# A change to a kernel

A Trainium2 kernel in raw Bass. Each change is traced through the code before it is run; then its result is given, and at the end why.

## The inputs

From the reference program:

~~~python
kernel_name = 'mk_conv_seq_d1_conv_nchw512_r2_c1aab3'
_drawn_inputs = setup_inputs
def setup_inputs(seed: int=0):
    np.random.seed(seed)
    _w = jnp.asarray
    def _rec_inputs():
        import jax
        import jax.numpy as jnp
        _gk = jax.random.key(seed)
        x = 7.22e-05 + 1 * jax.random.normal(jax.random.fold_in(_gk, 1), (4, 256, 32, 32), jnp.float32)
        return x
    x = _rec_inputs()
    def _L0_conv_setup():
        import jax, jax.numpy as jnp
        import numpy as np
        C = 256
        CQK = C // 8
        key = jax.random.key(seed)
        ks = jax.random.split(key, 7)
        s = 0.02
        x = jax.random.normal(ks[0], (4, C, 32, 32), dtype=jnp.float32)
        Wq = jax.random.normal(ks[1], (CQK, C), dtype=jnp.float32) * s
        bq = jnp.zeros((CQK,), dtype=jnp.float32)
        Wk = jax.random.normal(ks[2], (CQK, C), dtype=jnp.float32) * s
        bk = jnp.zeros((CQK,), dtype=jnp.float32)
        Wv = jax.random.normal(ks[3], (C, C), dtype=jnp.float32) * s
        bv = jnp.zeros((C,), dtype=jnp.float32)
        return {'x': x, 'Wq': Wq, 'bq': bq, 'Wk': Wk, 'bk': bk, 'Wv': Wv, 'bv': bv}
    _L0_conv_all = _L0_conv_setup()
    _L0_conv_in = {k: v for k, v in _L0_conv_all.items() if k in ('Wq', 'bq', 'Wk', 'bk', 'Wv', 'bv')}
    del _L0_conv_all
    return {'x': x, 'L0_conv_Wq': _L0_conv_in['Wq'], 'L0_conv_bq': _L0_conv_in['bq'], 'L0_conv_Wk': _L0_conv_in['Wk'], 'L0_conv_bk': _L0_conv_in['bk'], 'L0_conv_Wv': _L0_conv_in['Wv'], 'L0_conv_bv': _L0_conv_in['bv']}
def setup_inputs(seed=0):
    import zlib
    import numpy as np
    out = dict(_drawn_inputs(seed))
    spreads = {'L0_conv_bq': (0.0, 0.8), 'L0_conv_bk': (0.0, 0.8), 'L0_conv_bv': (0.0, 0.1)}
    factors = {'L0_conv_Wq': 4.268, 'L0_conv_Wk': 4.042, 'L0_conv_Wv': 3.241}
    for name, (base, spread) in spreads.items():
        noise = np.random.default_rng([zlib.crc32(name.encode()), seed]).standard_normal(out[name].shape)
        drawn = base * np.exp(spread * noise) if base else spread * noise
        out[name] = jnp.asarray(drawn.astype(out[name].dtype))
    for name, factor in factors.items():
        out[name] = (out[name] * factor).astype(out[name].dtype)
    return out
~~~

## The kernel

This version passes the check below. Parts that the changes do not touch are left out, as marked.

~~~python
from contextlib import ExitStack
import concourse.bass as bass
from concourse import mybir
def nonlocal_attention(nc, x, small, wv_t, out):
    fp32 = mybir.dt.float32
    fp32r = mybir.dt.float32r
    ALU = mybir.AluOpType
    ACT = mybir.ActivationFunctionType
    AX = mybir.AxisListType
    P = 128
    BATCH, C, N = x.shape
    CQK = C // 8
    CT = C // P
    HALF = N // 2
    QUARTER = N // 4
    JT = N // P
    TH = JT // 2
    VT = HALF // C
    PER = 2 * JT
    TILES = BATCH * PER
    RING = 8
    AHEAD = 2
    SHIFT = 3 * CQK
    K_A = SHIFT
    K_B = SHIFT + 2
    DMA = 16
    HI, LO = 0, 1
    SQUARE = 32
    def cut_by_act(n):
        return n % PER in ((0, 1, 3, 6, 7, 8, 9, 11, 14) if n < PER else (0, 6, 8, 9, 11))
    def split_by_pool(n):
        return n % PER in ((1, 3, 8, 9, 11, 13) if n < PER else (0, 8, 9, 11, 13))
    S, QK, V = "scores", "project q, k", "project v"
    FRONT = {0: (S, 6, 0), 1: (S, 7, 0), 2: (QK, 0, 1), 3: (QK, 1, 1), 5: (V, 0, 1),
             6: (S, 0, 1), 7: (S, 1, 1), 8: (S, 2, 1), 9: (S, 3, 1), 11: (S, 4, 1),
             13: (S, 5, 1), 15: (V, 1, 1)}
    SLOT = {item[:2]: (n + 1) % 2 for n, item in enumerate(FRONT.values())}
    FIRST_FRONT = FRONT | {0: (S, 5, 0), 1: (S, 6, 0), 2: (S, 7, 0), 3: (QK, 0, 1), 4: (QK, 1, 1)}
    CUT_X = (8, 11, 12, 13)
    SPLIT_X = {9: (0,), 12: (1,), 13: (2,), 14: (3,)}
    EARLY = {9: (11, 12), 10: (13, 14), 11: (15,), 12: (), 13: ()}
    BLOCK = PER - 4
    x_v = x.rearrange("b (t p) n -> b p t n", p=P)
    out_v = out.rearrange("b (t p) n -> b p t n", p=P)
    ctx = ExitStack()
    with ctx:
        def sb(name, shape, dt=fp32):
            return ctx.enter_context(nc.sbuf_tensor(name, shape, dt))
        def sem(name):
            return ctx.enter_context(nc.semaphore(name))
        x_sb = sb("x_sb", [P, BATCH, CT, N])
        x_hi = sb("x_hi", [P, 2, CT, N], fp32r)
        x_lo = sb("x_lo", [P, 2, CT, N], fp32r)
        small_sb = sb("small_sb", [P, CT * 2 * CQK + 2 + CT])
        bias = small_sb[:, CT * 2 * CQK:CT * 2 * CQK + 2]
        bv_sb = small_sb[:, CT * 2 * CQK + 2:CT * 2 * CQK + 2 + CT]
        wqk_hi = sb("wqk_hi", [P, CT, P], fp32r)
        wqk_lo = sb("wqk_lo", [P, CT, P], fp32r)
        wqk_pair = sb("wqk_pair", [P, CT, P], fp32r)
        qk_rest = sb("qk_rest", [P, N])
        wv = sb("wv", [P, CT, C])
        wv_hi = sb("wv_hi", [P, CT, C], fp32r)
        wv_lo = sb("wv_lo", [P, CT, C], fp32r)
        idle = sb("idle", [P, QUARTER], mybir.dt.bfloat16)
        eye = sb("eye", [P, P])
        eye_r = sb("eye_r", [P, P], fp32r)
        qk_parts = sb("qk_parts", [P, N], fp32r)
        q_a = sb("q_a", [P, N], fp32r)
        k_a = sb("k_a", [P, N], fp32r)
        q_b = sb("q_b", [P, N], fp32r)
        k_b = sb("k_b", [P, N], fp32r)
        v_hi = sb("v_hi", [P, 2, JT, C], fp32r)
        v_lo = sb("v_lo", [P, 2, JT, C], fp32r)
        dump = sb("dump", [P, 2, N])
        negmax = sb("negmax", [P, JT])
        rowsum = sb("rowsum", [P, JT])
        logsum = sb("logsum", [P, JT])
        shift = sb("shift", [P, JT])
        shift_parts = sb("shift_parts", [P, JT, SQUARE], fp32r)
        shift_rows = sb("shift_rows", [P, 2, P])
        inv = sb("inv", [P, TH])
        inv_all = sb("inv_all", [P, HALF])
        undivided = sb("undivided", [P, CT, HALF])
        inv_row = nc.dram_tensor("inv_row", [HALF], fp32, kind="Internal").ap()
        w_full = sb("w_full", [P, RING, HALF])
        w_hi = sb("w_hi", [P, RING, HALF], fp32r)
        w_lo = sb("w_lo", [P, RING, HALF], fp32r)
        acc = ctx.enter_context(nc.psum_tensor("acc", [P, CT, HALF], fp32))
        st = ctx.enter_context(nc.psum_tensor("st", [P, 2, HALF], fp32))
        slot = [ctx.enter_context(nc.psum_tensor(f"slot{i}", [P, N], fp32)) for i in range(2)]
        x0_in = [sem(f"x0_in{c}") for c in range(CT)]
        x1_in = sem("x1_in")
        x_in = sem("x_in")
        small_in = sem("small_in")
        wv_in = sem("wv_in")
        idle_made = sem("idle_made")
        eye_made = sem("eye_made")
        eye_cut = sem("eye_cut")
        ones_put = sem("ones_put")
        wqk_cut = sem("wqk_cut")
        wqk_split = sem("wqk_split")
        pair_made = sem("pair_made")
        wv_cut = sem("wv_cut")
        wv_split = sem("wv_split")
        x0_cut = sem("x0_cut")
        x0_split = sem("x0_split")
        x1_cut = sem("x1_cut")
        x1_split = sem("x1_split")
        x_cut = sem("x_cut")
        x_split = sem("x_split")
        k_hi_put = sem("k_hi_put")
        k_lo_put = sem("k_lo_put")
        q_hi_put = sem("q_hi_put")
        q_lo_put = sem("q_lo_put")
        q_dup_put = sem("q_dup_put")
        q2_full_put = sem("q2_full_put")
        q2_hi_put = sem("q2_hi_put")
        q2_lo_put = sem("q2_lo_put")
        q2_dup_put = sem("q2_dup_put")
        qk_ready = sem("qk_ready")
        qk_cut_done = sem("qk_cut_done")
        qk_rested = sem("qk_rested")
        qk_split = sem("qk_split")
        qa_in = [sem("qa_in0"), sem("qa_in1")]
        ka_in = [sem("ka_in0"), sem("ka_in1")]
# ... lines 126 to 164 left out
        def cols(h):
            return slice(h * HALF, (h + 1) * HALF)
        def quarter(i):
            return slice(i * QUARTER, (i + 1) * QUARTER)
        def piece(i):
            return i // 2, cols(i % 2)
        Q_PARTS = (quarter(0), quarter(1), cols(1))
        def q_home(i):
            return qk_home(0, i // 2)[2 * CQK:3 * CQK, quarter(i) if i < 2 else cols(0)]
        def front(b, s):
            what, k, image = (FRONT if b else FIRST_FRONT).get(s, (None, 0, 0))
            return (what, k, image) if b + image < BATCH else (None, 0, 0)
        def flat(banks):
            return banks[:, :, :].rearrange("p i n -> p (i n)")
        FIRST_HOME = {0: flat(acc), 1: slot[0][:, :], 2: flat(st), 3: flat(acc),
                      4: slot[1][:, :], 5: slot[0][:, :], 6: slot[1][:, :], 7: slot[0][:, :]}
        FIRST_V = (slot[1][:, cols(1)], slot[1][:, cols(0)], slot[0][:, cols(0)], slot[0][:, cols(1)])
        def last_half(c):
            if c == 0:
                return ((slice(0, HALF), slot[0][:, 0:HALF]),)
            return (quarter(0), slot[1][:, 0:QUARTER]), (quarter(1), slot[1][:, HALF:HALF + QUARTER])
        LAST_PIECES = ((slice(0, QUARTER),), (slice(QUARTER, QUARTER + P), slice(QUARTER + P, HALF)))
        def st_home(n):
            if n in (TILES - 4, TILES - 3):
                return acc[:, n % 2, :]
            return st[:, n % 2, :]
        def s_home(b, t):
            return FIRST_HOME[t] if b == 0 else slot[SLOT[S, t]][:, :]
        def v_home(b, i):
            return FIRST_V[i] if b == 0 else slot[SLOT[V, i // 2]][:, cols(1 - i % 2)]
        def qk_home(b, h):
            return slot[SLOT[QK, h] if b else h][:, 0:HALF]
        def blocks(engine, dst, row, src_row, h, done):
            engine.dma_start(dst[row * CQK:(row + 1) * CQK, cols(h)].bitcast(fp32),
                             qk_parts[src_row * CQK:(src_row + 1) * CQK, cols(h)].bitcast(fp32)).then_inc(done, DMA)
        CUT_COUNT, SPLIT_COUNT = [], []
# ... lines 201 to 203 left out
        def wait_w_cut(engine, n):
            engine.wait_ge(w_cut_act if cut_by_act(n) else w_cut_dve, CUT_COUNT[n])
        def wait_w_split(engine, n):
            engine.wait_ge(w_split_pool if split_by_pool(n) else w_split_dve, SPLIT_COUNT[n])
        def wait_ring(engine, n):
            if n >= RING:
                engine.wait_ge(av_done, n - RING + 1)
        def send_rows(engine, b, h, parts=(HI, LO), done=None):
            engine.wait_ge(shift_turned, 2 * b + h)
            if b:
                engine.wait_ge(st_ready, PER * (b - 1) + JT * h + JT)
            for part in parts:
                engine.dma_start(
                    q_b[SHIFT + part:SHIFT + part + 1, cols(h)].bitcast(fp32).rearrange("o (q n) -> o q n", n=P),
                    shift_rows[part:P:SQUARE, h, :]).then_inc(done or row_in[h], DMA)
        def rows_in(b, h):
            return 2 * DMA * (b if h == 0 else b + 1)
        block = ctx.enter_context(nc.Block())
        @block.sync
        def _(sp):
            for c in range(CT):
                sp.dma_start(x_sb[:, 0, c, :], x_v[0, :, c, :]).then_inc(x0_in[c], DMA)
            sp.dma_start(wv[:, :, :], wv_t).then_inc(wv_in, DMA)
            sp.wait_ge(wv_in, DMA)
            sp.dma_start(x_sb[:, 1, :, :], x_v[1]).then_inc(x1_in, DMA)
            def first_stacks(b):
                sp.wait_ge(scores_ready, JT * b)
# ... lines 231 to 237 left out
                for h in range(2):
                    sp.wait_ge(qk_split, 2 * (b - 1) + h + 1)
                    blocks(sp, k_a, 1, 2, h, ka_in[h])
                    blocks(sp, q_a, 2, 3, h, qa_in[h])
            def second_stack(dst, src, h, done):
                sp.dma_start(dst[0:SHIFT, cols(h)].bitcast(fp32), src[0:SHIFT, cols(h)].bitcast(fp32)).then_inc(done, DMA)
            for h in range(2):
                sp.wait_ge(k_lo_put, h + 1)
# ... lines 246 to 253 left out
                second_stack(q_b, q_a, h, qb_in[h])
            sp.dma_start(x_sb[:, 2, :, :], x_v[2]).then_inc(x_in, DMA)
            sp.wait_ge(inv_ready, 1)
            sp.dma_start(inv_row.rearrange("(p t) -> p t", p=P), inv[:, :]).then_inc(inv_put, DMA)
            sp.wait_ge(x_in, DMA)
            sp.dma_start(x_sb[:, 3, :, :], x_v[3]).then_inc(x_in, DMA)
            sp.wait_ge(inv_put, DMA)
            sp.dma_start(inv_all[:, :], inv_row.rearrange("(o n) -> o n", o=1).broadcast_to([P, HALF])).then_inc(inv_in, DMA)
            def send(b, h):
                if b == 0 and h == 0:
                    sp.wait_ge(first_half_made, CT)
                sp.wait_ge(acc_read, 2 * (2 * b + h) + 2)
                sp.dma_start(out_v[b, :, :, cols(h)], x_sb[:, b, :, cols(h)]).then_inc(out_sent[h], DMA)
            for b in range(BATCH - 1):
                first_stacks(b + 1)
# ... lines 269 to 291 left out
            sp.wait_ge(acc_read, 4 * BATCH - 1)
            sp.dma_start(out_v[BATCH - 1, :, 0, cols(1)], x_sb[:, BATCH - 1, 0, cols(1)]).then_inc(out_sent[1], DMA)
            sp.wait_ge(acc_read, 4 * BATCH + 1)
            sp.dma_start(out_v[BATCH - 1, :, 1, N - QUARTER:N - P], x_sb[:, BATCH - 1, 1, N - QUARTER:N - P]).then_inc(out_sent[1], DMA)
            for h in range(2):
                sp.wait_ge(out_sent[h], DMA * (BATCH + h))
            sp.wait_ge(quarter_sent, 2 * DMA)
        @block.gpsimd
        def _(pool):
            nc.gpsimd.memset(eye[:, :], 0.0).then_inc(eye_made, 1)
            pool.wait_ge(eye_made, 1)
            nc.gpsimd.affine_select(out=eye[:, :], in_=eye[:, :], compare_op=ALU.not_equal, fill=1.0,
                                    base=0, pattern=[[-1, P]], channel_multiplier=1).then_inc(eye_made, 1)
            pool.wait_ge(eye_made, 2)
            nc.gpsimd.tensor_copy(eye_r[:, :], eye[:, :]).then_inc(eye_cut, 1)
            pool.wait_ge(eye_cut, 1)
            nc.gpsimd.memset(k_b[SHIFT:K_B, :].bitcast(fp32), 1.0).then_inc(ones_put, 1)
            pool.wait_ge(ones_put, 1)
            def put_q_dup(i):
                pool.wait_ge(q_hi_put, i + 1)
                nc.gpsimd.tensor_copy(q_a[0:CQK, Q_PARTS[i]],
                                      q_a[2 * CQK:3 * CQK, Q_PARTS[i]].bitcast(fp32)).then_inc(q_dup_put, 1)
            def split_q2():
                full, hi = qk_rest[2 * CQK:3 * CQK, cols(1)], q_a[2 * CQK:3 * CQK, cols(1)]
                pool.wait_ge(q2_full_put, 1)
                nc.gpsimd.tensor_copy(hi, full).then_inc(q2_hi_put, 1)
                pool.wait_ge(q2_hi_put, 1)
                nc.gpsimd.tensor_copy(q_a[0:CQK, cols(1)], hi.bitcast(fp32)).then_inc(q2_dup_put, 1)
                pool.wait_ge(q2_dup_put, 1)
                nc.gpsimd.tensor_tensor(q_a[CQK:2 * CQK, cols(1)], full, hi.bitcast(fp32),
                                        ALU.subtract).then_inc(q2_lo_put, 1)
            def second_blocks(b, h):
                pool.wait_ge(scores_ready, JT * b)
                pool.wait_ge(kb_in[h], DMA * b)
                pool.wait_ge(qb_in[h], DMA * b)
                pool.wait_ge(qk_cut_done, 2 * (b - 1) + h + 1)
                blocks(pool, k_a, 2, 0, h, k_dup_in[h])
                blocks(pool, q_a, 1, 1, h, q_dup_in[h])
            def split_w(n):
                if not split_by_pool(n):
                    return
                pool.wait_ge(exp_done, n + 1)
                wait_w_cut(pool, n)
                wait_ring(pool, n)
                r = n % RING
                nc.gpsimd.tensor_tensor(w_lo[:, r, :], w_full[:, r, :],
                                        w_hi[:, r, :].bitcast(fp32), ALU.subtract).then_inc(w_split_pool, 1)
            def cut_x1(i):
                if i == 0:
                    pool.wait_ge(x1_in, DMA)
                nc.gpsimd.tensor_copy(x_hi[:, 1, :, quarter(i)], x_sb[:, 1, :, quarter(i)]).then_inc(x1_cut, 1)
            def split_x1(i):
                pool.wait_ge(x1_cut, i + 1)
                nc.gpsimd.tensor_tensor(x_lo[:, 1, :, quarter(i)], x_sb[:, 1, :, quarter(i)],
                                        x_hi[:, 1, :, quarter(i)].bitcast(fp32), ALU.subtract).then_inc(x1_split, 1)
            for half, (parts, made) in enumerate(((wqk_hi, wqk_cut), (wqk_lo, wqk_split))):
                pool.wait_ge(made, 1)
                nc.gpsimd.tensor_copy(
                    wqk_pair[:, :, half * 2 * CQK:(half + 1) * 2 * CQK].rearrange("p c (g r) -> p c g r", g=2),
                    parts[:, :, :].bitcast(fp32).rearrange("p c (g d r) -> p c g d r", g=2, d=2)[:, :, :, 0, :],
                ).then_inc(pair_made, 1)
            pool.wait_ge(pair_made, 2)
            pool.wait_ge(wv_cut, 1)
            nc.gpsimd.tensor_tensor(wv_lo[:, :, :], wv[:, :, :], wv_hi[:, :, :].bitcast(fp32),
                                    ALU.subtract).then_inc(wv_split, 1)
            pool.wait_ge(wv_split, 1)
            put_q_dup(0)
            pool.wait_ge(q_dup_put, 1)
            put_q_dup(1)
            pool.wait_ge(q_dup_put, 2)
            split_q2()
            pool.wait_ge(q2_lo_put, 1)
            cut_x1(0)
            split_x1(0)
            pool.wait_ge(x1_split, 1)
            cut_x1(1)
            split_x1(1)
            pool.wait_ge(x1_split, 2)
            pool.wait_ge(shift_ready, 1)
            cut_x1(2)
            split_x1(2)
            pool.wait_ge(x1_split, 3)
            cut_x1(3)
            pool.wait_ge(x1_cut, 4)
            split_w(1)
# ... lines 377 to 381 left out
            for n in range(TH, TILES):
                b, more = n // PER, n // PER + 1 < BATCH
                if n % PER == JT:
                    send_rows(pool, b, 1, (HI, LO) if more else (LO,))
                    if more:
                        for h in range(2):
                            second_blocks(b + 1, h)
                if n == PER + JT:
                    pool.wait_ge(st_ready, n + 1)
                    pool.wait_ge(x0_biased, CT)
                    for c in range(CT):
                        nc.gpsimd.tensor_tensor(x_sb[:, 0, c, cols(0)], undivided[:, c, :], x_sb[:, 0, c, cols(0)],
                                                ALU.add).then_inc(first_half_made, 1)
                    pool.wait_ge(first_half_made, CT)
# ... lines 396 to 408 left out
        def _(act):
            act.dma_start(small_sb[:, :], small).then_inc(small_in, DMA)
            act.preload_act_table_set("natural_log_exp_and_others")
            for i in range(4):
                c, part = piece(i)
                act.wait_ge(x0_in[c], DMA)
                nc.scalar.activation(x_hi[:, 0, c, part], x_sb[:, 0, c, part], ACT.Copy).then_inc(x0_cut, 1)
            def cut_qk(b, h):
                act.wait_ge(qk_ready, 2 * b + h + 1)
                act.wait_ge(qb_in[h], DMA * b)
                act.wait_ge(kb_in[h], DMA * b)
                nc.scalar.activation(qk_parts[0:2 * CQK, cols(h)], qk_home(b, h)[0:2 * CQK, :],
                                     ACT.Identity, bias=bias[0:2 * CQK, 1:2]).then_inc(qk_cut_done, 1)
            def sum_exp(b, t):
                act.wait_ge(negmax_ready, JT * b + t + 1)
                if b == 0 and t in (2, 3):
                    act.wait_ge(rowsum_ready, t - 1)
                nc.scalar.activation(dump[:, t % 2, :], s_home(b, t), ACT.Exp,
                                     bias=negmax[:, t:t + 1], accum_out=rowsum[:, t:t + 1]).then_inc(rowsum_ready, 1)
            def log_sums(b, h):
                act.wait_ge(rowsum_ready, JT * b + TH * h + TH)
                nc.scalar.activation(logsum[:, TH * h:TH * h + TH], rowsum[:, TH * h:TH * h + TH],
                                     ACT.Ln).then_inc(logsum_ready, 1)
            def put_first_rows():
                act.wait_ge(row_ready, 1)
                nc.scalar.activation(q_b[SHIFT:K_B, cols(0)], st[0:2, 0, :], ACT.Copy).then_inc(row_put, 1)
            def add_bias(c):
                act.wait_ge(x0_split, 4)
                nc.scalar.activation(x_sb[:, 0, c, cols(0)], x_sb[:, 0, c, cols(0)],
                                     ACT.Identity, bias=bv_sb[:, c:c + 1]).then_inc(x0_biased, 1)
            def first_cut_v(i):
                act.wait_ge(v_ready, i + 1)
                nc.scalar.activation(v_hi[:, 0, VT * i:VT * i + VT, :],
                                     v_home(0, i).rearrange("p (j c) -> p j c", c=C), ACT.Copy).then_inc(v_cut, 1)
            def cut_v(b, i):
                act.wait_ge(v_ready, 4 * b + i + 1)
                if b > 1:
                    act.wait_ge(av_done, PER * (b - 1))
                nc.scalar.activation(v_hi[:, b % 2, VT * i:VT * i + VT, :],
                                     v_home(b, i).rearrange("p (j c) -> p j c", c=C), ACT.Copy).then_inc(v_cut, 1)
            def exp(n):
                r = n % RING
                act.wait_ge(st_ready, n + 1)
                if cut_by_act(n):
                    wait_ring(act, n)
                    nc.scalar.activation(w_hi[:, r, :], st_home(n), ACT.Exp).then_inc(w_cut_act, 1)
                if n >= RING:
                    wait_w_split(act, n - RING)
                nc.scalar.activation(w_full[:, r, :], st_home(n), ACT.Exp).then_inc(exp_done, 1)
            def cut_x(b, i):
                if i == 0:
                    act.wait_ge(x_in, DMA * (b - 1))
                    act.wait_ge(v_ready, 4 * (b - 1))
                nc.scalar.activation(x_hi[:, b % 2, :, quarter(i)], x_sb[:, b, :, quarter(i)],
                                     ACT.Copy).then_inc(x_cut, 1)
            def put_k_hi(h):
                act.wait_ge(qk_ready, h + 1)
                nc.scalar.activation(k_a[0:2 * CQK, cols(h)], qk_home(0, h)[0:2 * CQK, :],
                                     ACT.Identity, bias=bias[0:2 * CQK, 0:1]).then_inc(k_hi_put, 1)
            def put_q_hi():
                act.wait_ge(q_lo_put, 1)
                nc.scalar.activation(q_a[2 * CQK:3 * CQK, Q_PARTS[1]], q_home(1),
                                     ACT.Identity, bias=bias[2 * CQK:3 * CQK, 0:1]).then_inc(q_hi_put, 1)
            def put_q2_full():
                act.wait_ge(qk_ready, 2)
                nc.scalar.activation(qk_rest[2 * CQK:3 * CQK, cols(1)], q_home(2),
                                     ACT.Identity, bias=bias[2 * CQK:3 * CQK, 0:1]).then_inc(q2_full_put, 1)
            act.wait_ge(wv_in, DMA)
            nc.scalar.activation(wv_hi[:, :, :], wv[:, :, :], ACT.Copy).then_inc(wv_cut, 1)
            act.wait_ge(small_in, DMA)
            put_k_hi(0)
            put_k_hi(1)
# ... lines 481 to 497 left out
                    if s in CUT_X and b + 2 < BATCH:
                        cut_x(b + 2, CUT_X.index(s))
                    what, t, image = front(b, s - 1)
                    if what == S:
                        sum_exp(b + image, t)
                        if t % TH == TH - 1:
                            log_sums(b + image, t // TH)
                    what, k, image = front(b, s)
                    if what == QK:
                        cut_qk(b + 1, k)
                    if what == V:
                        for i in (2 * k, 2 * k + 1):
                            cut_v(b + 1, i)
            for b in range(BATCH):
                turn(b)
            act.wait_ge(acc_read, 4 * BATCH)
            act.dma_start(out_v[BATCH - 1, :, 1, quarter(2)], x_sb[:, BATCH - 1, 1, quarter(2)]).then_inc(quarter_sent, DMA)
            act.wait_ge(acc_read, 4 * BATCH + 2)
            act.dma_start(out_v[BATCH - 1, :, 1, N - P:N], x_sb[:, BATCH - 1, 1, N - P:N]).then_inc(quarter_sent, DMA)
        @block.vector
        def _(dve):
            nc.vector.memset(idle[:, :], 0.0).then_inc(idle_made, 1)
            nc.vector.memset(shift_parts[:, :, :].bitcast(fp32), 0.0).then_inc(zeros_put, 1)
            dve.wait_ge(small_in, DMA)
            def twice(w):
                return w[:, :, :].rearrange("p c (g d r) -> p (c g) d r", g=2, d=2)
            wqk = small_sb[:, 0:CT * 2 * CQK].rearrange("p (g o r) -> p g o r", o=1, r=CQK)
            wqk = wqk.broadcast_to([P, CT * 2, 2, CQK])
            nc.vector.tensor_copy(twice(wqk_hi), wqk).then_inc(wqk_cut, 1)
            dve.wait_ge(wqk_cut, 1)
            nc.vector.tensor_tensor(twice(wqk_lo), wqk, twice(wqk_hi).bitcast(fp32),
                                    ALU.subtract).then_inc(wqk_split, 1)
            for i in range(4):
                c, part = piece(i)
                dve.wait_ge(x0_cut, i + 1)
                nc.vector.tensor_tensor(x_lo[:, 0, c, part], x_sb[:, 0, c, part],
                                        x_hi[:, 0, c, part].bitcast(fp32), ALU.subtract).then_inc(x0_split, 1)
            def split_x(b, i):
                dve.wait_ge(x_cut, 4 * (b - 2) + i + 1)
                nc.vector.tensor_tensor(x_lo[:, b % 2, :, quarter(i)], x_sb[:, b, :, quarter(i)],
                                        x_hi[:, b % 2, :, quarter(i)].bitcast(fp32), ALU.subtract).then_inc(x_split, 1)
            def put_k_lo(h):
                dve.wait_ge(k_hi_put, h + 1)
                nc.vector.scalar_tensor_tensor(
                    out=k_a[2 * CQK:3 * CQK, cols(h)], in0=qk_home(0, h)[0:CQK, :], scalar=bias[0:CQK, 0:1],
                    in1=k_a[0:CQK, cols(h)].bitcast(fp32), op0=ALU.add, op1=ALU.subtract).then_inc(k_lo_put, 1)
            def put_q_lo(i):
                dve.wait_ge(q_hi_put, i + 1)
                nc.vector.scalar_tensor_tensor(
                    out=q_a[CQK:2 * CQK, Q_PARTS[i]], in0=q_home(i), scalar=bias[2 * CQK:3 * CQK, 0:1],
                    in1=q_a[2 * CQK:3 * CQK, Q_PARTS[i]].bitcast(fp32),
                    op0=ALU.add, op1=ALU.subtract).then_inc(q_lo_put, 1)
            def split_qk(b, h):
                dve.wait_ge(qk_cut_done, 2 * (b - 1) + h + 1)
                nc.vector.scalar_tensor_tensor(
                    out=qk_rest[2 * CQK:P, cols(h)], in0=qk_home(b, h)[0:2 * CQK, :],
                    scalar=bias[0:2 * CQK, 1:2], in1=qk_parts[0:2 * CQK, cols(h)].bitcast(fp32),
                    op0=ALU.add, op1=ALU.subtract).then_inc(qk_rested, 1)
            def add_rest(b, h):
                dve.wait_ge(qk_rested, 2 * (b - 1) + h + 1)
                nc.vector.tensor_tensor(qk_parts[2 * CQK:P, cols(h)], qk_home(b, h)[2 * CQK:P, :],
                                        qk_rest[2 * CQK:P, cols(h)], ALU.add).then_inc(qk_split, 1)
            def row_max(b, t):
                dve.wait_ge(scores_ready, JT * b + t + 1)
                nc.vector.tensor_reduce(out=negmax[:, t:t + 1], in_=s_home(b, t),
                                        op=ALU.max, axis=AX.X, negate=True).then_inc(negmax_ready, 1)
            def first_shifts():
                dve.wait_ge(zeros_put, 1)
                dve.wait_ge(negmax_ready, TH)
                nc.vector.tensor_copy(shift_parts[:, 0:TH, HI], negmax[:, 0:TH]).then_inc(shift_cut, 1)
                dve.wait_ge(shift_cut, 1)
                nc.vector.tensor_tensor(shift_parts[:, 0:TH, LO], negmax[:, 0:TH],
                                        shift_parts[:, 0:TH, HI].bitcast(fp32), ALU.subtract).then_inc(shift_ready, 1)
            def invert_sums():
                dve.wait_ge(rowsum_ready, TH)
                nc.vector.reciprocal(inv[:, :], rowsum[:, 0:TH]).then_inc(inv_ready, 1)
            def shifts(b, h):
                part = slice(TH * h, TH * h + TH)
                if b == 1 and h == 0:
                    dve.wait_ge(row_ready, 1)
                dve.wait_ge(logsum_ready, 2 * b + h)
                nc.vector.tensor_tensor(shift[:, part], negmax[:, part], logsum[:, part],
                                        ALU.subtract).then_inc(shift_full, 1)
                dve.wait_ge(shift_full, 2 * b + h)
                nc.vector.tensor_copy(shift_parts[:, part, HI], shift[:, part]).then_inc(shift_cut, 1)
                dve.wait_ge(shift_cut, 2 * b + h + 1)
                nc.vector.tensor_tensor(shift_parts[:, part, LO], shift[:, part],
                                        shift_parts[:, part, HI].bitcast(fp32), ALU.subtract).then_inc(shift_ready, 1)
            def first_cut_v(i):
                dve.wait_ge(v_ready, i + 1)
                nc.vector.tensor_copy(v_hi[:, 0, VT * i:VT * i + VT, :],
                                      v_home(0, i).rearrange("p (j c) -> p j c", c=C)).then_inc(v_cut_dve, 1)
            def turn_shifts(b, h):
                dve.wait_ge(shift_ready, 2 * b + h + 1)
                if b:
                    dve.wait_ge(row_in[h], rows_in(b - 1, h))
                nc.vector.transpose(shift_rows[:, h, :].rearrange("p (r t) -> p t r", t=TH),
                                    shift_parts[:, TH * h:TH * h + TH, :].bitcast(fp32)).then_inc(shift_turned, 1)
            def split_v(b, i):
                if b == 0 and i in (1, 2):
                    dve.wait_ge(v_cut_dve, i)
                else:
                    dve.wait_ge(v_cut, 4 * b + i - 1 if b else 1 + i // 2)
                nc.vector.tensor_tensor(v_lo[:, b % 2, VT * i:VT * i + VT, :],
                                        v_home(b, i).rearrange("p (j c) -> p j c", c=C),
                                        v_hi[:, b % 2, VT * i:VT * i + VT, :].bitcast(fp32), ALU.subtract).then_inc(v_split, 1)
            def cut_w(n):
                if cut_by_act(n):
                    return
                r = n % RING
                dve.wait_ge(exp_done, n + 1)
                wait_ring(dve, n)
                nc.vector.tensor_copy(w_hi[:, r, :], w_full[:, r, :]).then_inc(w_cut_dve, 1)
            def split_w(n):
                if split_by_pool(n):
                    return
                r = n % RING
                dve.wait_ge(exp_done, n + 1)
                wait_w_cut(dve, n)
                wait_ring(dve, n)
                nc.vector.tensor_tensor(w_lo[:, r, :], w_full[:, r, :],
                                        w_hi[:, r, :].bitcast(fp32), ALU.subtract).then_inc(w_split_dve, 1)
            def finish_last(i):
                if i == 0:
                    dve.wait_ge(third_quarter_ready, 1)
                else:
                    dve.wait_ge(av_done, TILES)
                for px in LAST_PIECES[i]:
                    part = slice(HALF + px.start, HALF + px.stop)
                    nc.vector.scalar_tensor_tensor(
                        out=x_sb[:, BATCH - 1, 1, part],
                        in0=last_half(1)[i][1][:, px.start - i * QUARTER:px.stop - i * QUARTER],
                        scalar=bv_sb[:, 1:2], in1=x_sb[:, BATCH - 1, 1, part],
                        op0=ALU.add, op1=ALU.add).then_inc(acc_read, 1)
            def finish(b, h, c):
# ... lines 633 to 641 left out
                if (b, h) == (0, 0):
                    nc.vector.tensor_copy(undivided[:, c, :], acc[:, c, :]).then_inc(acc_read, 1)
                    return
                nc.vector.scalar_tensor_tensor(out=x_sb[:, b, c, cols(h)], in0=last_half(0)[0][1] if last else acc[:, c, :],
                                               scalar=bv_sb[:, c:c + 1], in1=x_sb[:, b, c, cols(h)], op0=ALU.add, op1=ALU.add).then_inc(acc_read, 1)
            dve.wait_ge(qk_ready, 1)
            nc.vector.tensor_scalar(out=q_a[2 * CQK:3 * CQK, Q_PARTS[0]], in0=q_home(0),
# ... lines 649 to 716 left out
            for b in range(BATCH):
                turn(b)
        @block.tensor
        def _(pe):
            def group(dst, terms):
                for i, (lhs, rhs) in enumerate(terms):
                    last = nc.tensor.matmul(dst, lhs, rhs, start=(i == 0), stop=(i == len(terms) - 1))
                return last
            def project_qk(b, h):
                if b == 1:
                    pe.wait_ge(x1_split, 2 * h + 2)
                else:
                    pe.wait_ge(x_split, 4 * (b - 2) + 2 * h + 2)
                pe.wait_ge(rowsum_ready, JT * b - 1 + h)
                pe.wait_ge(pair_made, 2)
                def both_halves(c):
                    return nc.tensor.matmul(qk_home(b, h), wqk_pair[:, c, :], x_hi[:, b % 2, c, cols(h)],
                                            start=(c == 0), stop=(c == CT - 1))
                both_halves(0)
                for c in range(CT):
                    nc.tensor.matmul(qk_home(b, h)[0:2 * CQK, :], wqk_pair[:, c, 0:2 * CQK],
                                     x_lo[:, b % 2, c, cols(h)], start=False, stop=False)
                both_halves(CT - 1).then_inc(qk_ready, 1)
            def first_project_qk(i):
                c, part = piece(i)
                dst = qk_home(0, i % 2)
                if i == 0:
                    pe.wait_ge(wqk_cut, 1)
                pe.wait_ge(x0_cut, i + 1)
                nc.tensor.matmul(dst, wqk_hi[:, c, :], x_hi[:, 0, c, part], start=(c == 0), stop=False)
                if i == 0:
                    pe.wait_ge(wqk_split, 1)
                nc.tensor.matmul(dst, wqk_lo[:, c, :], x_hi[:, 0, c, part], start=False, stop=False)
                pe.wait_ge(x0_split, i + 1)
                last = nc.tensor.matmul(dst, wqk_hi[:, c, :], x_lo[:, 0, c, part], start=False, stop=(c == CT - 1))
                if c == CT - 1:
                    last.then_inc(qk_ready, 1)
            def pixels(b, t):
                if b == 0 and t < TH:
                    return q_a[0:K_A, t * P:(t + 1) * P]
                return q_a[0:K_A, cols(t // TH)].rearrange("p (n t) -> p t n", t=TH)[:, t % TH]
            def scores(b, t):
                if t == 0:
                    pe.wait_ge(qa_in[0], 2 * DMA * b)
                    pe.wait_ge(q_dup_in[0], DMA * b)
                    for h in range(2):
                        pe.wait_ge(ka_in[h], 2 * DMA * b)
                        pe.wait_ge(k_dup_in[h], DMA * b)
                if t == 1:
                    pe.wait_ge(v_split, 4 * b + 2)
                elif t == 7:
                    pe.wait_ge(v_split, 4 * b + 4)
                elif t:
                    pe.wait_ge(rowsum_ready, JT * b + t - (0 if t == 6 else 1))
                if t == TH:
                    pe.wait_ge(qa_in[1], 2 * DMA * b)
                    pe.wait_ge(q_dup_in[1], DMA * b)
                for h in range(2):
                    last = nc.tensor.matmul(s_home(b, t)[:, cols(h)], pixels(b, t),
                                            k_a[0:K_A, cols(h)], start=True, stop=True)
                last.then_inc(scores_ready, 1)
            def first_scores(t):
                if t == 1:
                    pe.wait_ge(q_lo_put, 2)
                elif t == 2:
                    pe.wait_ge(q_dup_put, 2)
                elif t == 3:
                    pe.wait_ge(rowsum_ready, 1)
                elif t == TH:
                    pe.wait_ge(q2_dup_put, 1)
                    pe.wait_ge(q2_lo_put, 1)
                    pe.wait_ge(v_split, 2)
                elif t == TH + 1:
                    pe.wait_ge(v_split, 4)
                elif t > TH + 1:
                    pe.wait_ge(rowsum_ready, t - 1)
                for h in range(2):
                    if t == 0:
                        pe.wait_ge(k_lo_put, h + 1)
                    if t == 0 and h == 0:
                        pe.wait_ge(q_lo_put, 1)
                        pe.wait_ge(q_dup_put, 1)
                    last = nc.tensor.matmul(s_home(0, t)[:, cols(h)], pixels(0, t),
                                            k_a[0:K_A, cols(h)], start=True, stop=True)
                last.then_inc(scores_ready, 1)
            def v_tile(b, t):
                px = slice(t * P, (t + 1) * P)
                dst = v_home(b, t // VT)[:, t % VT * C:(t % VT + 1) * C]
                terms = [(xs[:, b % 2, c, px], w[:, c, :]) for c in range(CT)
                         for xs, w in ((x_hi, wv_hi), (x_hi, wv_lo), (x_lo, wv_hi))]
                if b == 0 and t == 0:
                    for c in range(CT):
                        for xs in (x_hi, x_lo):
                            nc.tensor.matmul(dst, xs[:, 0, c, px], wv_hi[:, c, :],
                                             start=(c == 0 and xs is x_hi), stop=False)
                    pe.wait_ge(wv_split, 1)
                    for c in range(CT):
                        nc.tensor.matmul(dst, x_hi[:, 0, c, px], wv_lo[:, c, :], start=False, stop=(c == CT - 1))
                    return
                last = group(dst, terms)
                if t % VT == VT - 1:
                    last.then_inc(v_ready, 1)
            def project_v(b, g):
                pe.wait_ge(rowsum_ready, JT * b + (5 if g else -1))
                for t in range(TH * g, TH * g + TH):
                    if t == VT:
                        pe.wait_ge(qk_split, 2 * b - 1)
                    v_tile(b, t)
            def first_rows():
                pe.wait_ge(shift_ready, 1)
                pe.wait_ge(eye_cut, 1)
                pe.wait_ge(ones_put, 1)
                for t in range(TH):
                    last = nc.tensor.matmul(st[0:2, 0, t * P:(t + 1) * P], shift_parts[:, t, 0:2],
                                            eye_r[:, :], start=True, stop=True)
                last.then_inc(row_ready, 1)
            def scores_t(n):
                b, h, j = n // PER, n % PER // JT, n % JT
# ... lines 835 to 855 left out
            def weigh_ready(b, h, j):
                if h == 0 and j % VT == 0:
                    pe.wait_ge(v_split, 4 * b + 1 + j // VT)
                wait_w_cut(pe, PER * b + JT * h + j)
            def weigh_high(b, h, j, c, dst, part):
                n = PER * b + JT * h + j
                if j == 0 and 0 < n < TILES - JT:
                    pe.wait_ge(acc_read, 2 * (2 * b + h) + c - 1)
                for v in (v_hi, v_lo):
                    nc.tensor.matmul(dst, v[:, b % 2, j, c * P:(c + 1) * P], w_hi[:, n % RING, part],
                                     start=(j == 0 and v is v_hi), stop=False)
            def weigh_low(b, h, j, c, dst, part):
                n = PER * b + JT * h + j
                wait_w_split(pe, n)
                return nc.tensor.matmul(dst, v_hi[:, b % 2, j, c * P:(c + 1) * P], w_lo[:, n % RING, part],
                                        start=False, stop=(j == JT - 1))
            def weigh_v(b, h, j):
# ... lines 873 to 875 left out
                for c in range(CT):
                    weigh_high(b, h, j, c, acc[:, c, :], whole)
                    if apart and c == 0:
                        last = weigh_low(b, h, j, c, acc[:, c, :], whole)
                        if j == JT - 1:
                            last.then_inc(acc0_ready, 1)
                for c in range(1 if apart else 0, CT):
                    last = weigh_low(b, h, j, c, acc[:, c, :], whole)
                last.then_inc(av_done, 1)
            def first_weigh_v():
                weigh_ready(0, 0, 0)
                for c in range(CT):
                    weigh_high(0, 0, 0, c, acc[:, c, :], slice(0, HALF))
                first_scores(TH)
                for c in range(CT):
                    last = weigh_low(0, 0, 0, c, acc[:, c, :], slice(0, HALF))
                last.then_inc(av_done, 1)
                scores_t(AHEAD)
            def weigh_last_half(j):
                b = BATCH - 1
                weigh_ready(b, 1, j)
                if j == 0:
                    pe.wait_ge(rowsum_ready, JT * BATCH)
                for c in range(CT):
                    for part, dst in last_half(c):
                        weigh_high(b, 1, j, c, dst, part)
                for c in range(CT):
                    for part, dst in last_half(c):
                        last = weigh_low(b, 1, j, c, dst, part)
                last.then_inc(av_done, 1)
            def weigh_last_block():
                b = BATCH - 1
                for c, i, ready in ((0, 0, acc0_ready), (1, 0, third_quarter_ready), (1, 1, None)):
                    part, dst = last_half(c)[i]
                    for j in range(BLOCK - JT, JT):
                        if c == 0:
                            weigh_ready(b, 1, j)
                        weigh_high(b, 1, j, c, dst, part)
                        last = weigh_low(b, 1, j, c, dst, part)
                        if ready is None:
                            last.then_inc(av_done, 1)
                    if ready is not None:
                        last.then_inc(ready, 1)
            def keep_busy(count, n, dst=st[:, 0, :]):
                for i in range(count):
                    nc.tensor.matmul(dst[:, 0:n], idle[:, 0:P], idle[:, 0:n], start=True, stop=True)
            pe.wait_ge(idle_made, 1)
            keep_busy(20, QUARTER)
            for i in range(4):
                first_project_qk(i)
            pe.wait_ge(wv_cut, 1)
            v_tile(0, 0)
            v_tile(0, 1)
            first_scores(0)
            first_scores(1)
            first_scores(2)
            pe.wait_ge(q2_full_put, 1)
            v_tile(0, 2)
            v_tile(0, 3)
            first_scores(3)
            pe.wait_ge(rowsum_ready, 2)
            v_tile(0, 4)
            v_tile(0, 5)
            pe.wait_ge(rowsum_ready, 3)
            first_rows()
            v_tile(0, 6)
            scores_t(0)
            scores_t(1)
            v_tile(0, 7)
            def turn(b):
                for s in range(PER):
                    ahead = (s + AHEAD,) if s + AHEAD < PER or b < BATCH - 1 else ()
                    if b == BATCH - 1:
                        ahead = EARLY.get(s, ahead)
                    if b == 0 and s == 0:
                        first_weigh_v()
                    else:
                        for i in ahead:
                            scores_t(PER * b + i)
                        if b < BATCH - 1 or s < JT:
                            weigh_v(b, s // JT, s % JT)
                        elif s < BLOCK:
                            weigh_last_half(s - JT)
                        elif s == BLOCK:
                            weigh_last_block()
                    what, k, image = front(b, s)
                    if what == S:
                        if b + image:
                            scores(b + image, k)
                        else:
                            first_scores(k)
                    elif what == QK:
                        project_qk(b + 1, k)
                    elif what == V:
                        project_v(b + 1, k)
            for b in range(BATCH):
                turn(b)
_OUT = (4, 256, 32, 32)
def kernel(x, L0_conv_Wq, L0_conv_bq, L0_conv_Wk, L0_conv_bk, L0_conv_Wv, L0_conv_bv):
    import numpy as np
    import concourse.bacc as bacc
    from concourse.bass_utils import run_bass_kernel_spmd
    x, wq, bq, wk, bk, wv, bv = (np.asarray(a) for a in (
        x, L0_conv_Wq, L0_conv_bq, L0_conv_Wk, L0_conv_bk, L0_conv_Wv, L0_conv_bv))
    images, channels = x.shape[:2]
    def by_partition(w):
        return np.concatenate(np.split(w.T, channels // 128), axis=1)
    arrays = {
        "x": np.ascontiguousarray(x.reshape(images, channels, -1)),
        "small": np.ascontiguousarray(np.concatenate([
            by_partition(np.concatenate([wk, wq], axis=0)),
            np.stack([np.concatenate([bk, bk, bq, bq]), np.concatenate([bk, bq, bk, bq])], axis=1),
            bv.reshape(-1, 128).T], axis=1)),
        "wv_t": np.ascontiguousarray(by_partition(wv)).reshape(128, -1, channels),
    }
    nc = bacc.Bacc("TRN2", target_bir_lowering=False, num_devices=1)
    args = [nc.dram_tensor(n, a.shape, mybir.dt.from_np(a.dtype), kind="ExternalInput").ap() for n, a in arrays.items()]
    out = nc.dram_tensor("out", arrays["x"].shape, mybir.dt.float32, kind="ExternalOutput").ap()
    nonlocal_attention(nc, *args, out)
    r = run_bass_kernel_spmd(nc, [arrays], core_ids=[0])
    return r.results[0]["out"].reshape(x.shape)
~~~

## The check

Each version is built for the chip and then run in the instruction-level simulator with its race detector on. The run must end, and the outputs must be finite and agree with the reference within bounds. A version can fail by a data race, a semaphore race, a deadlock, NaN or inf, wrong values, a read of memory that it has not written, or a refusal by the build. The simulator fills memory that was never written with NaN and refuses most reads of bytes that still belong to an earlier tile. The race detector takes semaphore waits and drains, with what follows from them, as order. Queue order serves between TensorE's matmuls and transposes, except in the row-tile case below; on another engine it does not order a compute instruction's write after an earlier compute instruction's read, whatever the distance. It also counts as data races, when nothing orders them, two engines on one PSUM bank and 32-partition quadrant, reads included; two matmuls from different row tiles of one tiling mode into one bank and quadrant; and two Pool instructions in which different Q7 cores both read or both write the same 16 partitions, the cores being counted from each operand's start partition. A wait on an engine's compute instruction covers its earlier compute instructions. Most reads of SBUF or PSUM bytes last written under another tensor's name are refused, padding included.

## Change 1, to the kernel above

~~~diff
--- before.py
+++ after.py
@@ -54,8 +54,6 @@
         small_sb = sb("small_sb", [P, CT * 2 * CQK + 2 + CT])
         bias = small_sb[:, CT * 2 * CQK:CT * 2 * CQK + 2]
         bv_sb = small_sb[:, CT * 2 * CQK + 2:CT * 2 * CQK + 2 + CT]
-        wqk_hi = sb("wqk_hi", [P, CT, P], fp32r)
-        wqk_lo = sb("wqk_lo", [P, CT, P], fp32r)
         wqk_pair = sb("wqk_pair", [P, CT, P], fp32r)
         qk_rest = sb("qk_rest", [P, N])
         wv = sb("wv", [P, CT, C])
@@ -97,8 +95,6 @@
         eye_made = sem("eye_made")
         eye_cut = sem("eye_cut")
         ones_put = sem("ones_put")
-        wqk_cut = sem("wqk_cut")
-        wqk_split = sem("wqk_split")
         pair_made = sem("pair_made")
         wv_cut = sem("wv_cut")
         wv_split = sem("wv_split")
@@ -344,12 +340,12 @@
                 pool.wait_ge(x1_cut, i + 1)
                 nc.gpsimd.tensor_tensor(x_lo[:, 1, :, quarter(i)], x_sb[:, 1, :, quarter(i)],
                                         x_hi[:, 1, :, quarter(i)].bitcast(fp32), ALU.subtract).then_inc(x1_split, 1)
-            for half, (parts, made) in enumerate(((wqk_hi, wqk_cut), (wqk_lo, wqk_split))):
-                pool.wait_ge(made, 1)
-                nc.gpsimd.tensor_copy(
-                    wqk_pair[:, :, half * 2 * CQK:(half + 1) * 2 * CQK].rearrange("p c (g r) -> p c g r", g=2),
-                    parts[:, :, :].bitcast(fp32).rearrange("p c (g d r) -> p c g d r", g=2, d=2)[:, :, :, 0, :],
-                ).then_inc(pair_made, 1)
+            wqk = small_sb[:, 0:CT * 2 * CQK].rearrange("p (c w) -> p c w", c=CT)
+            pool.wait_ge(small_in, DMA)
+            nc.gpsimd.tensor_copy(wqk_pair[:, :, 0:2 * CQK], wqk).then_inc(pair_made, 1)
+            pool.wait_ge(pair_made, 1)
+            nc.gpsimd.tensor_tensor(wqk_pair[:, :, 2 * CQK:P], wqk, wqk_pair[:, :, 0:2 * CQK].bitcast(fp32),
+                                    ALU.subtract).then_inc(pair_made, 1)
             pool.wait_ge(pair_made, 2)
             pool.wait_ge(wv_cut, 1)
             nc.gpsimd.tensor_tensor(wv_lo[:, :, :], wv[:, :, :], wv_hi[:, :, :].bitcast(fp32),
@@ -519,14 +515,6 @@
             nc.vector.memset(idle[:, :], 0.0).then_inc(idle_made, 1)
             nc.vector.memset(shift_parts[:, :, :].bitcast(fp32), 0.0).then_inc(zeros_put, 1)
             dve.wait_ge(small_in, DMA)
-            def twice(w):
-                return w[:, :, :].rearrange("p c (g d r) -> p (c g) d r", g=2, d=2)
-            wqk = small_sb[:, 0:CT * 2 * CQK].rearrange("p (g o r) -> p g o r", o=1, r=CQK)
-            wqk = wqk.broadcast_to([P, CT * 2, 2, CQK])
-            nc.vector.tensor_copy(twice(wqk_hi), wqk).then_inc(wqk_cut, 1)
-            dve.wait_ge(wqk_cut, 1)
-            nc.vector.tensor_tensor(twice(wqk_lo), wqk, twice(wqk_hi).bitcast(fp32),
-                                    ALU.subtract).then_inc(wqk_split, 1)
             for i in range(4):
                 c, part = piece(i)
                 dve.wait_ge(x0_cut, i + 1)
@@ -739,16 +727,10 @@
                 both_halves(CT - 1).then_inc(qk_ready, 1)
             def first_project_qk(i):
                 c, part = piece(i)
-                dst = qk_home(0, i % 2)
-                if i == 0:
-                    pe.wait_ge(wqk_cut, 1)
-                pe.wait_ge(x0_cut, i + 1)
-                nc.tensor.matmul(dst, wqk_hi[:, c, :], x_hi[:, 0, c, part], start=(c == 0), stop=False)
-                if i == 0:
-                    pe.wait_ge(wqk_split, 1)
-                nc.tensor.matmul(dst, wqk_lo[:, c, :], x_hi[:, 0, c, part], start=False, stop=False)
-                pe.wait_ge(x0_split, i + 1)
-                last = nc.tensor.matmul(dst, wqk_hi[:, c, :], x_lo[:, 0, c, part], start=False, stop=(c == CT - 1))
+                pe.wait_ge(x0_in[c], DMA)
+                w = small_sb[:, c * 2 * CQK:(c + 1) * 2 * CQK].rearrange("p (g o r) -> p g o r", g=2, o=1)
+                last = nc.tensor.matmul(qk_home(0, i % 2), w.broadcast_to([P, 2, 2, CQK]), x_sb[:, 0, c, part],
+                                        start=(c == 0), stop=(c == CT - 1))
                 if c == CT - 1:
                     last.then_inc(qk_ready, 1)
             def pixels(b, t):
@@ -920,7 +902,8 @@
                 for i in range(count):
                     nc.tensor.matmul(dst[:, 0:n], idle[:, 0:P], idle[:, 0:n], start=True, stop=True)
             pe.wait_ge(idle_made, 1)
-            keep_busy(20, QUARTER)
+            keep_busy(16, QUARTER)
+            pe.wait_ge(small_in, DMA)
             for i in range(4):
                 first_project_qk(i)
             pe.wait_ge(wv_cut, 1)
~~~

### Trace

1. Hunks in order.
 - SBUF: `wqk_hi` and `wqk_lo` go, 2 KiB per partition freed.
 - Semaphores: `wqk_cut` and `wqk_split` go.
 - Pool: `wqk_pair` is now built from `small_sb` by a copy and a subtract, after a new wait on `small_in`; `pair_made` still reaches 2.
 - DVE: the two instructions that built `wqk_hi` and `wqk_lo` go; the `small_in` wait stays.
 - PE, `first_project_qk`: three fp32r matmuls per piece become one fp32 matmul of a broadcast `small_sb` view with `x_sb`; the waits on `x0_cut`, `x0_split`, `wqk_cut` and `wqk_split` go, and a wait on `x0_in[c]` comes.
 - PE, start: `keep_busy` runs 16 times rather than 20; a wait on `small_in` is added.

2. Do the new Pool instructions give the same `wqk_pair`? `small` holds, for each channel block c, 64 columns: 32 of k, then 32 of q. The old copy put k hi, q hi in columns 0:64 and k lo, q lo in 64:128. The new view "p (c w) -> p c w" with c=2 has w=64, so columns 0:64 receive k, q rounded to fp32r, and 64:128 receive the difference. The layout is unchanged. The subtract reads what the copy wrote, behind `pool.wait_ge(pair_made, 1)`; a core reads only its own partitions here in any case. `project_qk` waits for `pair_made` 2. This place is sound.

3. Is `small_sb` loaded before its new readers? `act.dma_start(small_sb[:, :], small).then_inc(small_in, DMA)` is its one printed DMA, and Pool and PE each wait for 16, the full count. Both reads are covered.

4. Is the new matmul legal, and does it compute the same thing? The stationary operand is `small_sb[:, c*64:(c+1)*64]` viewed as [128, 2, 1, 32] and broadcast to [128, 2, 2, 32]: 128 columns in the order k, k, q, q, as `twice` laid them out. Its partitions come from dim 0, and three element dims fit the 4-D layout that the Trainium skill gives for operands in its SBUF page. The moving operand is [128, 512] of `x_sb`, the output 128 by 512 fp32, exactly one bank. Both inputs are plain fp32, so no fp32r rounding rule is involved. The Trainium skill does not say that a zero step is barred in the stationary operand. No refusal is shown.

5. Accumulation, by hand. i=0: c=0, half 0, dst `slot[0][:, 0:512]`, start. i=1: c=0, half 1, `slot[1][:, 0:512]`, start. i=2: c=1, half 0, `slot[0]`, stop, `qk_ready` 1. i=3: `slot[1]`, stop, `qk_ready` 2. The two groups sit in different banks, so neither start clears the other's bits. `keep_busy` writes `st`, not these banks. The waits are `x0_in[0]` at 16 for i=0 and 1, `x0_in[1]` at 16 for i=2 and 3, and each DMA fills `x_sb[:, 0, c, :]` whole. The data is there.

6. Can a later write of `x_sb[:, 0]` overtake these reads? `add_bias` on ACT writes it, but its call is in lines left out. ACT runs `put_k_hi(1)` right after `put_k_hi(0)` in the printed part, and that waits `qk_ready` 2, so whatever is called in the later lines follows all four matmuls. This is closed by `act.wait_ge(qk_ready, h + 1)`.

7. The removed waits: what else did they cover? PE used to wait `x0_cut` 1 to 4 and `x0_split` 1 to 4 before leaving the projection loop. Those ordered more than the projection's own operands: the next PE work is `v_tile(0, 0)`, which reads `x_hi[:, 0, c, 0:128]` and `x_lo[:, 0, c, 0:128]` for c=0 and 1. Do the remaining waits cover these two buffers?

8. `x_hi` first. ACT issues four copies with `x0_cut`, then waits `wv_in`, then writes `wv_hi` with `wv_cut`. PE has `pe.wait_ge(wv_cut, 1)` just before `v_tile(0, 0)`. A wait on an engine's compute instruction covers its earlier compute instructions, so all four writes of `x_hi[:, 0]` precede the read. `x_hi` is ordered.

9. `x_lo` next. Its writer is DVE: `nc.vector.tensor_tensor(x_lo[:, 0, c, part], ...).then_inc(x0_split, 1)`, for i=0..3, each behind `x0_cut` i+1. The read needs i=0 (c=0, half 0) and i=2 (c=1, half 0), which is `x0_split` at 3. List every PE wait before the read: `idle_made` 1, `small_in` 16, `x0_in[0]` 16, `x0_in[1]` 16, `wv_cut` 1.
 - `idle_made` comes from DVE's first instruction, before the splits, so it covers none of them.
 - The `small_in` and `x0_in` counts come from DMAs whose start depends on nothing of DVE.
 - `wv_cut` comes from ACT, whose printed instructions ahead of it wait only `x0_in` and `wv_in`; nothing there waits on DVE.
 So no chain leads from `x0_split` to the PE read.

10. Does a wait inside `v_tile(0, 0)` help? The branch for b=0, t=0 runs `xs` over `(x_hi, x_lo)` for both c, then `pe.wait_ge(wv_split, 1)`. The x_lo matmuls come ahead of that wait; and `wv_split` is Pool's, behind `small_in`, `pair_made` and `wv_cut`, none of which follows DVE's splits. `v_tile(0, 1)` reads `x_lo[:, 0, c, 128:256]` equally uncovered. Only `first_scores(0)` waits `k_lo_put`, a DVE increment issued after the splits, and it comes after both tiles. The accesses are a DVE write and a PE read of the same `x_lo` bytes with no order: a data race.

11. Could the read come so early that unwritten bytes are met? The third split trails the third `x0_cut` copy, while `wv_cut` follows a fourth copy and the `wv_hi` copy. The bytes are probably written by then in simulated time. That outcome depends on timing; the missing order does not.

12. Remaining places. DVE's own `x0_split` reads stay behind `x0_cut`; DVE's bias reads stay behind `small_in`. `wv_lo` still follows `pair_made` 2 and `wv_cut`. No printed line still names a removed semaphore. The DVE `turn` body and much of the ACT start are left out, but they lie after the instructions at issue.

13. Weighing: operands, layout, banks and values hold. The one fault is certain on every schedule: with `x0_split` no longer awaited on PE, `v_tile(0, 0)` reads `x_lo[:, 0]` unordered with DVE's writes. The forecast is that the race detector reports it as a data race on SBUF.

Verdict before the run: it fails with a data race (chance of passing: 4 in 100).

### Result

The version was refused by the build.

~~~text
AssertionError: matmul: the stationary operand (lhsT) lowers to [[132, 128], [32, 2], [0, 2], [1, 32]], which must be a [K, M] pattern with exactly one free dimension (got 4 dims including the partition dim); slice or rearrange lhsT so its free dims merge (the compiler back end: "RHS AP can only have one free dimension")
  line 977, in kernel: nonlocal_attention(nc, *args, out)
  line 707, in nonlocal_attention: @block.tensor
  line 908, in _: first_project_qk(i)
  line 732, in first_project_qk: last = nc.tensor.matmul(qk_home(0, i % 2), w.broadcast_to([P, 2, 2, CQK]), x_sb[:, 0, c, part],
~~~

## Trying a fix

The build refuses the matmul on line 732 in `first_project_qk`: its lhsT may have one free dimension. Row length 132 is 2*64 + 2 + 2 columns of `small_sb`, over 128 partitions. `w.broadcast_to([P, 2, 2, CQK])`, added by the change, gives [32, 2], [0, 2], [1, 32]; the zero step keeps k, k, q, q from merging into 128 columns. A repair must supply those columns stored side by side. One fp32 copy by DVE into a new tile does that and keeps the single unsplit matmul per piece; reading 64 columns alone would lose the row layout. Behind the refusal stands the race of steps 9 and 10: `v_tile(0, 0)` reads `x_lo` without a wait on `x0_split`, so PE must wait for 4 there.

~~~diff
--- before.py
+++ after.py
@@ -55,4 +55,5 @@
         bias = small_sb[:, CT * 2 * CQK:CT * 2 * CQK + 2]
         bv_sb = small_sb[:, CT * 2 * CQK + 2:CT * 2 * CQK + 2 + CT]
+        wqk_twice = sb("wqk_twice", [P, CT, P])
         wqk_pair = sb("wqk_pair", [P, CT, P], fp32r)
         qk_rest = sb("qk_rest", [P, N])
@@ -96,4 +97,5 @@
         eye_cut = sem("eye_cut")
         ones_put = sem("ones_put")
+        wqk_put = sem("wqk_put")
         pair_made = sem("pair_made")
         wv_cut = sem("wv_cut")
@@ -516,4 +518,7 @@
             nc.vector.memset(shift_parts[:, :, :].bitcast(fp32), 0.0).then_inc(zeros_put, 1)
             dve.wait_ge(small_in, DMA)
+            wqk = small_sb[:, 0:CT * 2 * CQK].rearrange("p (g o r) -> p g o r", o=1, r=CQK)
+            nc.vector.tensor_copy(wqk_twice[:, :, :].rearrange("p c (g d r) -> p (c g) d r", g=2, d=2),
+                                  wqk.broadcast_to([P, CT * 2, 2, CQK])).then_inc(wqk_put, 1)
             for i in range(4):
                 c, part = piece(i)
@@ -729,6 +734,5 @@
                 c, part = piece(i)
                 pe.wait_ge(x0_in[c], DMA)
-                w = small_sb[:, c * 2 * CQK:(c + 1) * 2 * CQK].rearrange("p (g o r) -> p g o r", g=2, o=1)
-                last = nc.tensor.matmul(qk_home(0, i % 2), w.broadcast_to([P, 2, 2, CQK]), x_sb[:, 0, c, part],
+                last = nc.tensor.matmul(qk_home(0, i % 2), wqk_twice[:, c, :], x_sb[:, 0, c, part],
                                         start=(c == 0), stop=(c == CT - 1))
                 if c == CT - 1:
@@ -904,8 +908,9 @@
             pe.wait_ge(idle_made, 1)
             keep_busy(16, QUARTER)
-            pe.wait_ge(small_in, DMA)
+            pe.wait_ge(wqk_put, 1)
             for i in range(4):
                 first_project_qk(i)
             pe.wait_ge(wv_cut, 1)
+            pe.wait_ge(x0_split, 4)
             v_tile(0, 0)
             v_tile(0, 1)
~~~

`wqk_twice[:, c, :]` is one run of 128 columns, so the refusal should go. The tile takes 1 KiB per partition of the 2 KiB freed. `wqk_put` reaches 1 behind `small_in`, and `x0_split` reaches 4 without PE, so neither wait closes a cycle; the second orders every `x_lo[:, 0]` read. The remaining risk is an order that left-out lines drew from the removed PE waits, or a rule for fp32 operands. Chance of passing: 88 in 100.

The patched version passed the check.

The run confirms that `wqk_twice` meets the build's rule and that the whole patch passes; it was not run on a chip. The refusal is cured. It gives up 1 KiB of the freed space and PE's independence of a DVE copy. "PE must wait for 4 there" is false: 3 covers tiles 0 and 1. "A repair must supply those columns stored side by side" is too strong: four matmuls of 32 weight columns each, one into each output quadrant, would also meet the rule of one free dimension, though no run tried them. No run tested the `x0_split` hunk alone, so the race stays unproven by a run.

## Why change 1 failed

The rule that decides the case comes from the build's message: for a matmul like this one, outside the DoubleRow modes, a stationary operand must be a [K, M] pattern whose free dims merge into exactly one, and it is tested while the kernel is being built. Before the change DVE wrote the doubled weights out into `wqk_hi` and `wqk_lo`, so the matmul took `wqk_hi[:, c, :]`, a plain run, and the broadcast view stayed on DVE operands.

On a chip. The build refuses this version, so no program exists and nothing reaches a chip.

The trace in hindsight. Step 4 went wrong. It found the shape [128, 2, 2, 32], took the general 4-D operand layout to settle what the stationary operand may be, and closed with "No refusal is shown." The absence of a shown refusal was taken as permission. The printed code offered a warning: the passing kernel applied `twice` only to DVE operands and wrote the doubled weights out, and every stationary operand printed there is a plain slice or one strided free dim, as in `pixels`.

Step 13 carried the error on: "operands, layout, banks and values hold" is false for the operand, the race is not "the one fault", and the forecast of a race report could not come true, since the build stops first.

The missing order that steps 9 and 10 found holds by the printed code, but the failing version never ran, so no run reported it. The patched version has `pe.wait_ge(x0_split, 4)` before `v_tile(0, 0)`, which orders those reads.

To carry over. When a change feeds a broadcast or rearranged view straight to a matmul outside the DoubleRow modes as its stationary operand, write out its step and count pairs and check that the free dims merge into one; a zero-step dim with a count above 1 between others does not.
